# A change to a kernel

A Trainium2 kernel in raw Bass. Each change is traced through the code before it is run; then its result is given, and at the end why.

## The inputs

From the reference program:

~~~python
kernel_name = 'mk_metaformer_d1_conv_nhwc256_r4_6f48cd'
~~~

The reference program's inputs, by name, type and shape:

~~~text
x: float32 [2, 128, 16, 64]
L0_conv_t_norm: float32 [6, 64]
L0_conv_t_Win: float32 [6, 64, 296]
L0_conv_t_cw: float32 [6, 4, 160]
L0_conv_t_cb: float32 [6, 160]
L0_conv_t_dtb: float32 [6, 8]
L0_conv_t_Alog: float32 [6, 8]
L0_conv_t_D: float32 [6, 8]
L0_conv_t_gn: float32 [6, 128]
L0_conv_t_Wout: float32 [6, 128, 64]
L0_conv_b_norm: float32 [6, 64]
L0_conv_b_Win: float32 [6, 64, 296]
L0_conv_b_cw: float32 [6, 4, 160]
L0_conv_b_cb: float32 [6, 160]
L0_conv_b_dtb: float32 [6, 8]
L0_conv_b_Alog: float32 [6, 8]
L0_conv_b_D: float32 [6, 8]
L0_conv_b_gn: float32 [6, 128]
L0_conv_b_Wout: float32 [6, 128, 64]
L0_ffn_gate_w: float32 [64, 16]
L0_ffn_gate_b: float32 [16]
L0_ffn_w1: float32 [16, 64, 128]
L0_ffn_w2: float32 [16, 64, 128]
L0_ffn_w3: float32 [16, 128, 64]
~~~

## The kernel

This version passes the check below. Parts that the changes do not touch are left out, as marked.

~~~python
from contextlib import ExitStack
import concourse.bass as bass
from concourse import mybir
ALU = mybir.AluOpType
ACT = mybir.ActivationFunctionType
AX = mybir.AxisListType
# ... lines 7 to 12 stand in the diff
NPAIR = TOK // P
NL = 6
DIN = 128
NST = 16
HEADS = 8
HD = DIN // HEADS
DCONV = 4
CONVD = DIN + 2 * NST
PROJ = 2 * DIN + 2 * NST + HEADS
SEQ = (128, 16)
QS = (P // SEQ[0], P // SEQ[1])
BANDS = 16
E = 16
# ... lines 26 to 32 stand in the diff
R_BLK = R_TOP
FAR = -30000.0
CK = 512
NCK = TOK // CK
W_C0 = 0
# ... lines 38 to 44 stand in the diff
W_ALL = W_NA + HEADS
def build(nc, a, out, n_layers=NL):
    with ExitStack() as ctx:
        def sb(name, shape, dt=F32):
            return ctx.enter_context(nc.sbuf_tensor(name, shape, dt))
        def sem(name):
            return ctx.enter_context(nc.semaphore(name))
        bank = [ctx.enter_context(nc.psum_tensor(f"bank{i}", [P, CK], F32)) for i in range(8)]
        ident = sb("ident", [P, P])
        identb = sb("identb", [P, P], BF16)
        tri = [sb("tri_time", [P, P]), sb("tri_bands", [P, P])]
        mean64 = sb("mean64", [P, P])
        ones3 = sb("ones3", [P, P], BF16)
        target = [sb(f"target{u}", [P, BH, P], BF16) for u in range(2)]
# ... lines 59 to 66 stand in the diff
        wide = [(SEQ[s] + DCONV - 1) * QS[s] for s in range(2)]
        h_pad = [sb(f"h_pad{s}", [P, NPAIR, wide[s]]) for s in range(2)]
# ... lines 69 to 74 stand in the diff
        dta_log = sb("dta_log", [P, NPAIR * BH])
        rest = sb("rest", [P, NPAIR * BH])
        parts = sb("parts", [P, NPAIR, R_TOP], BF16)
        cum_t = sb("cum_t", [P, NPAIR, P], BF16)
        sig = sb("sig", [P, NBATCH * CONVD])
        sigz = sb("sigz", [P, NBATCH * P])
        xbc = [sb(f"xbc{u}", [P, NBATCH, CONVD]) for u in range(2)]
        z_all = sb("z_all", [P, NPAIR, NBATCH, P])
        bt = [sb(f"bt{u}", [2 * QUAD, P]) for u in range(2)]
        ct = [sb(f"ct{u}", [2 * QUAD, P]) for u in range(2)]
        gm = [sb(f"gm{u}", [P, NBATCH, P]) for u in range(2)]
# ... lines 86 to 91 left out
        on = [sb(f"on{u}", [P, P]) for u in range(2)]
# ... lines 93 to 97 left out
        s_ld = sem("x_loaded")
        s_wld = sem("weights_loaded")
        s_const = sem("constants_made")
        s_wd = sem("weights_made")
        s_bld = sem("bias_rows_placed")
        s_ln = sem("norm_step")
        s_tp = sem("norm_transposed")
        s_x0 = sem("x0_ready")
        win_raw = z_all[:].rearrange("p a b c -> p (a b c)")[:, 0:2 * NL * PROJ].rearrange(
            "p (s l n) -> p s l n", s=2, l=NL)
        cw_raw = em[0][:].rearrange("p a b c -> p (a b c)")[:, 0:2 * NL * CONVD].rearrange(
            "p (s l n) -> p s l n", s=2, l=NL)
        cw_raw2 = em[1][:].rearrange("p a b c -> p (a b c)")[:, 0:2 * NL * CONVD].rearrange(
            "p (s l n) -> p s l n", s=2, l=NL)
        wout_raw = rstd[:, 0:2 * NL * C].rearrange("p (s l n) -> p s l n", s=2, l=NL)
        small = sb("small", [P, 2, NL, 2])
        hd_raw = sb("hd_raw", [P, 2, NL, 2, HEADS])
        cb_raw = sb("cb_raw", [2 * NL * CONVD // 16, 16])
        cb_rest = sb("cb_rest", [2 * NL * CONVD // 16, 16])
        cb_part = sb("cb_part", [2 * NL * CONVD // 16, NPART, 16], BF16)
        CBROWS = NL * CONVD // 16
        names = ("t", "b")
# ... lines 120 to 131 stand in the diff
            "cum_hi", "cum_rest", "cum_mid", "cum_lo", "parts_transposed", "cum_t_ready"))
        s_wcur = sem("current_weights")
        s_st = [sem("slot0_staged"), sem("slot1_staged")]
        s_tg = [sem("target0_staged"), sem("target1_staged")]
        s_proj, s_zp, s_sg, s_sgz, s_xbc, s_z, s_bt, s_btc, s_g, s_gm = (sem(n) for n in (
            "projected", "z_projected", "sigmoid_step", "sigmoid_z_step", "xbc_ready", "z_ready", "bc_transposed",
            "bc_copied", "g_ready", "gm_ready"))
        s_seg, s_exp, s_m, s_xdt, s_xd, s_y, s_yg = (sem(n) for n in (
            "seg_ready", "exp_done", "m_ready", "xdt_ready", "xd_ready", "y_ready", "y_gated"))
        s_ysq, s_o, s_ss, s_rr, s_on, s_x = (sem(n) for n in (
            "y_squared", "o_ready", "ss_ready", "r_step", "o_normed", "x_updated"))
        s_xs, s_mx, s_rx = (sem(n) for n in ("x_squared", "x_mean_square", "rx_step"))
# ... lines 144 to 159 left out
        s_out = sem("out_stored")
        s_ew = sem("expert_weights_loaded")
        s_bt2, s_x1, s_gate, s_mix, s_prob = (sem(n) for n in (
            "conv_transposed", "x1_ready", "gate_ready", "mix_step", "prob_exp"))
        s_xq, s_h12, s_sil, s_hid, s_eo, s_acc = (sem(n) for n in (
# ... lines 165 to 167 left out
        def hcols(s, j):
            return h_pad[s][:].rearrange("p j v -> p (j v)")[:, bass.ds(j * wide[s], wide[s])]
        def part(r):
            return parts[:, :, BH * r:BH * (r + 1)]
        def lhs(s, ap, first):
            return ap[:, QS[s] * first:QS[s] * first + P]
# ... lines 174 to 191 left out
        def h_done(g):
            return NCK + NPAIR * g
# ... lines 194 to 199 left out
        def _(sp):
# ... lines 201 to 203 left out
            for s, nm in enumerate(names):
                for d in range(2):
                    rows = slice(C * d, C * d + C)
                    sp.dma_start(win_raw[rows, s], a[f"{nm}_Win"].rearrange("l c n -> c l n")).then_inc(s_wld, 16)
                    sp.dma_start(small[rows, s, :, 0:1], a[f"{nm}_norm"].rearrange("l (c o) -> c l o", o=1),
                                 allow_slow_non_contiguous=True).then_inc(s_wld, 16)
                    sp.dma_start(cw_raw[rows, s], a[f"{nm}_cw"][:, d, :].partition_broadcast(C)).then_inc(s_wld, 16)
                    sp.dma_start(cw_raw2[rows, s], a[f"{nm}_cw"][:, 2 + d, :].partition_broadcast(C)).then_inc(s_wld, 16)
                sp.dma_start(small[:, s, :, 1:2], a[f"{nm}_gn"].rearrange("l (c o) -> c l o", o=1),
                                 allow_slow_non_contiguous=True).then_inc(s_wld, 16)
# ... lines 214 to 228 stand in the diff
                    def stage_in(m, u, first):
                        j = 2 * m + u
                        if not first:
                            sp.wait_ge(s_zp, NPAIR * g + j - 1)
                        for b in range(2):
                            src = hcols(s, j)[C * b:C * b + C, :]
                            sp.dma_start(slot[s][u][b][0:C, :], src).then_inc(s_st[u], 16)
                            sp.dma_start(slot[s][u][b][C:P, 0:wide[s] - QS[s]], src[:, QS[s]:wide[s]]).then_inc(s_st[u], 16)
                    def target_in(m, u, first):
                        j = 2 * m + u
                        if first and u == 0:
                            sp.wait_ge(s_ct, 2 * g + 2)
                        if not first:
                            sp.wait_ge(s_seg, 4 * (NPAIR * g + j - 1))
                        for r in range(NPART):
                            sp.dma_start(target[u][R_ONE + r:R_ONE + r + 1, :, :],
                                         cum_t[BH * r:BH * (r + 1), bass.ds(j, 1), :].rearrange("h o t -> h (o t)")
                                         ).then_inc(s_tg[u], 16)
# ... lines 247 to 252 stand in the diff
                        for u in range(2):
                            stage_in(m, u, False)
                            target_in(m, u, False)
            sp.wait_ge(s_x, NPAIR * 2 * n_layers)
            sp.wait_ge(s_h, h_done(2 * n_layers))
            for b in range(2):
                rows = slice(C * b, C * b + C)
                sp.dma_start(w1s[rows], a["w1"].rearrange("e c h -> c e h")).then_inc(s_ew, 16)
                sp.dma_start(w2s[rows], a["w2"].rearrange("e c h -> c e h")).then_inc(s_ew, 16)
                sp.dma_start(gate_w[rows, b, :], a["gate_w"]).then_inc(s_ew, 16)
            sp.dma_start(w3s, a["w3"].rearrange("e h c -> h e c")).then_inc(s_ew, 16)
            sp.dma_start(gate_b[:], a["gate_b"].partition_broadcast(P)).then_inc(s_ew, 16)
            sp.wait_ge(s_acc, N_ACC)
# ... lines 266 to 268 left out
            sp.wait_ge(s_out, 16 * NBATCH)
        @block.gpsimd
        def _(pool):
            made = [0]
            def const(ins):
                made[0] += 1
                ins.then_inc(s_const, 1)
                pool.wait_ge(s_const, made[0])
# ... lines 277 to 294 left out
            for u in range(2):
                const(pool.memset(target[u][:], 0.0))
                v = target[u][0:R_TOP]
                for r in range(NPART):
                    const(pool.affine_select(out=v, in_=v, compare_op=ALU.not_equal, fill=-1.0, base=-BH * r,
                                             pattern=[[-1, BH], [0, P]], channel_multiplier=1))
                v = target[u][R_BLK:P].rearrange("p h (k t) -> p h k t", k=NBLK)
                const(pool.affine_select(out=v, in_=v, compare_op=ALU.is_ge, fill=FAR, base=0,
                                         pattern=[[0, BH], [1, NBLK], [0, P // NBLK]], channel_multiplier=-1))
            const(pool.memset(cum_t[:], 0.0))
            v = cum_t[R_BLK:P].rearrange("p h (k t) -> p h k t", k=NBLK)
            const(pool.affine_select(out=v, in_=v, compare_op=ALU.not_equal, fill=1.0, base=0,
                                     pattern=[[0, NPAIR], [-1, NBLK], [0, P // NBLK]], channel_multiplier=1))
            const(pool.memset(eps6[:], 1e-6))
            const(pool.memset(eps5[:], 1e-5))
            const(pool.memset(mean_y[:], 1.0 / DIN))
# ... lines 311 to 316 stand in the diff
                const(pool.memset(h_pad[s][:], 0.0))
            const(pool.memset(gate_w[:], 0.0))
# ... lines 319 to 335 stand in the diff
                        pool.wait_ge(s_xbc, n + 1)
                        if not first:
                            pool.wait_ge(s_y, n - 1)
                        for b in range(NBATCH):
                            for r in range(2):
                                ins = pool.tensor_tensor(
                                    out=xdt[u][:, b, :, r, HD * r:HD * (r + 1)],
                                    in0=xbc[u][:, b, 0:DIN].rearrange("p (k r d) -> p k r d", r=2, d=HD)[:, :, r, :],
                                    in1=dtl[:, bass.ds(BH * j, BH)].rearrange(
                                        "p (b k r) -> p b k r", b=NBATCH, r=2)[:, b, :, r:r + 1]
                                        .to_broadcast([P, HEADS // 2, HD]),
                                    op=ALU.mult)
                        ins.then_inc(s_xdt, 1)
                        pool.tensor_tensor(
# ... lines 350 to 352 left out
                            op=ALU.mult).then_inc(s_xd, 1)
                    def add_x(m, u, first):
                        n, j = NPAIR * g + 2 * m + u, 2 * m + u
                        pool.wait_ge(s_on, n + 1)
                        pool.tensor_tensor(out=x_out(s, j), in0=of_tile(on[u][:]), in1=x_from(s, j),
                                           op=ALU.add).then_inc(s_x, 1)
                    def norm_x(m, u):
                        n, j = NPAIR * g + 2 * m + u, 2 * m + u
                        pool.wait_ge(s_rx, 2 * n + 2)
                        pool.tensor_tensor(out=h_out(s, j), in0=x_out(s, j), in1=of_tile(rx[u][:]),
                                           op=ALU.mult).then_inc(s_h, 1)
# ... lines 364 to 378 left out
        def _(pe):
            pe.wait_ge(s_const, N_CONST)
            def to_features(done, tiles, count):
                for j in range(NPAIR):
                    t = pe.transpose(bank[j // 4][:, P * (j % 4):P * (j % 4) + P], tiles(j), ident[:])
# ... lines 384 to 387 left out
            for c in range(NCK):
                pe.wait_ge(s_sq, c + 1)
                pe.matmul(bank[c][:], mean64[:], sq[:, CK * c:CK * (c + 1)],
                          start=True, stop=True).then_inc(s_ms, 1)
            with pe.Fori(0, n_layers) as layer:
# ... lines 393 to 405 stand in the diff
                        if not first:
                            pe.wait_ge(s_xbc, n)
                        for b in range(2):
                            src = slot[s][u][b][:]
                            o = bank[0][:, CONVD * b:CONVD * (b + 1)]
                            pe.matmul(o, ones3[:], bcur[s][:], start=True, stop=False, skip_group_check=True)
                            pe.matmul(o, lhs(s, src, 0), w[:, W_C0:W_C0 + CONVD], start=False,
                                      stop=False, skip_group_check=True)
# ... lines 414 to 421 stand in the diff
                        mm.then_inc(s_zp, 1)
                    def turn_bc(m, u, first):
                        n = NPAIR * g + 2 * m + u
                        pe.wait_ge(s_xbc, n + 1)
                        if not first:
                            pe.wait_ge(s_gm, n)
                        for k in range(2):
                            for b in range(2):
                                row = QUAD * (2 * k + b)
                                t = pe.matmul(bank[4][row:row + NST, 0:P],
# ... lines 432 to 443 stand in the diff
                        n = NPAIR * g + 2 * m + u
                        b, hh = q // 2, q % 2
                        if q == 0:
                            pe.wait_ge(s_tg[u], 16 * NPART * ((NPAIR // 2) * g + m + 1))
                        if not first:
                            pe.wait_ge(s_exp, 4 * n + q - 1)
                        tile = cum_t[:, bass.ds(2 * m + u, 1), :].rearrange("p o t -> p (o t)")
                        h0 = HEADS * b + 4 * hh
                        pe.matmul(bank[2 + hh][:], tile, target[u][:, h0:h0 + 4, :].rearrange("p h t -> p (h t)"),
                                  start=True, stop=True).then_inc(s_seg, 1)
                    def mix_states(m, u, first, second):
                        n = NPAIR * g + 2 * m + u
                        pe.wait_ge(s_xd, n + 1)
# ... lines 457 to 460 left out
                        for b in range(2):
                            pe.matmul(bank[5][:, P * b:P * (b + 1)], xd[u][:, b, :], ident[:], start=True,
                                      stop=False, skip_group_check=True)
                            pe.wait_ge(s_m, 4 * n + 2 * b + 2)
                            for r in range(2):
                                for k in range(HEADS // 2):
                                    mm = pe.matmul(bank[5][QUAD * k:QUAD * (k + 1), P * b:P * (b + 1)],
# ... lines 468 to 478 stand in the diff
                        mm.then_inc(s_o, 1)
                        pe.wait_ge(s_ysq, n + 1)
                        if not first:
                            pe.wait_ge(s_rr, 2 * n - 1)
                        for b in range(2):
                            mm = pe.matmul(bank[7][C * b:C * (b + 1), 0:P], mean_y[:], ysq[u][:, b, :],
                                           start=True, stop=True)
                        mm.then_inc(s_ss, 1)
# ... lines 487 to 493 left out
                    def step(m, u, j=None):
                        nxt = (m + (u + 1) // 2, (u + 1) % 2)
                        prv = (m + (u - 1) // 2, (u - 1) % 2)
# ... lines 497 to 521 stand in the diff
                    pe.wait_ge(s_lo, g + 1)
                    for i in range(2):
                        ptb = bank[6 + i][:].bitcast(BF16)
                        for k in range(NPAIR // 2):
                            t = pe.transpose(ptb[0:R_TOP, P * k:P * (k + 1)], parts[:, NPAIR // 2 * i + k, :],
# ... lines 527 to 533 stand in the diff
                        step(m, 0)
                        step(m, 1)
                    for j in range(NPAIR - 2, NPAIR + 2):
                        step(j // 2, j % 2, j)
            pe.wait_ge(s_x, NPAIR * 2 * n_layers)
            to_features(s_bt2, lambda j: x_io[0][:, P * j:P * j + P], 0)
            pe.wait_ge(s_x1, NCK)
# ... lines 541 to 543 left out
            for j in range(NPAIR):
                if j % 4 == 0:
                    pe.wait_ge(s_x0, NCK + j // 4 + 1)
                mm = pe.matmul(bank[4][:, NBATCH * E * j:NBATCH * E * (j + 1)], x_io[1][:, P * j:P * j + P],
                               gate_w[:].rearrange("p b e -> p (b e)"), start=True, stop=True)
            mm.then_inc(s_gate, 1)
            pe.wait_ge(s_mix, MIX_STEPS)
            with pe.Fori(0, NCK) as q:
                base = NSTEP * q
                def expert_in(i):
# ... lines 554 to 558 left out
                    rows = slice(C * b, C * b + C)
# ... lines 560 to 562 left out
                def expert_out(i):
# ... lines 564 to 567 left out
                    for t in range(4):
                        mm = pe.matmul(bank[6 + i % 2][:, C * t:C * (t + 1)], hid[i % 3][:, P * t:P * (t + 1)],
                                       w3s[:, e, :], start=True, stop=True)
                    mm.then_inc(s_eo, 1)
# ... lines 572 to 578 left out
        def _(act):
            def norm_scalar(k, eps):
# ... lines 581 to 583 left out
                act.activation(stat2[:], stat2[:], ACT.Ln, bias=eps[:], scale=1.0 / C).then_inc(s_ln, 1)
# ... lines 585 to 587 left out
            act.wait_ge(s_const, N_CONST)
            act.wait_ge(s_wld, 16 * N_WDMA)
            act.activation(hd_raw[:, :, :, 1, :], hd_raw[:, :, :, 1, :], ACT.Exp).then_inc(s_ea, 1)
            norm_scalar(0, eps6)
            act.wait_ge(s_x0, NCK)
            for c in range(NCK):
                act.activation(sq[:, CK * c:CK * (c + 1)], x_io[0][:, CK * c:CK * (c + 1)],
                               ACT.Square).then_inc(s_sq, 1)
            for c in range(NCK):
                act.wait_ge(s_ms, c + 1)
                act.activation(rstd[:, CK * c:CK * (c + 1)], bank[c][:], ACT.Ln,
                               bias=eps6[:]).then_inc(s_lnv, 1)
            for c in range(NCK):
                act.wait_ge(s_lnv, c + 1)
                r = rstd[:, CK * c:CK * (c + 1)]
                act.activation(r, r, ACT.Exp, scale=-0.5).then_inc(s_rstd, 1)
# ... lines 604 to 615 stand in the diff
                        act.activation(t, t, ACT.Ln, bias=1.0).then_inc(sg, 1)
                        act.wait_ge(sg, 3 * n + 2)
                        act.activation(t, t, ACT.Exp, scale=-1.0).then_inc(sg, 1)
                    def gate_x(m, u, first):
                        n = NPAIR * g + 2 * m + u
                        act.wait_ge(s_proj, n + 1)
                        if not first:
                            act.wait_ge(s_xbc, n)
                        sigmoid(sig[:], bank[0][:, 0:NBATCH * CONVD], s_sg, n)
                    def gate_z(m, u, first):
                        n = NPAIR * g + 2 * m + u
                        act.wait_ge(s_zp, n + 1)
                        if not first:
                            act.wait_ge(s_z, n)
                        sigmoid(sigz[:], bank[1][:, 0:NBATCH * P], s_sgz, n)
                    def copy_bc(m, u):
                        act.wait_ge(s_bt, NPAIR * g + 2 * m + u + 1)
                        act.activation(bt[u][:], bank[4][0:2 * QUAD, 0:P], ACT.Copy).then_inc(s_btc, 1)
                        act.activation(ct[u][:], bank[4][2 * QUAD:P, 0:P], ACT.Copy).then_inc(s_btc, 1)
# ... lines 635 to 647 left out
                    def root(t, src, sg, n):
                        act.activation(t, src, ACT.Ln, bias=eps6[:]).then_inc(sg, 1)
                        act.wait_ge(sg, 2 * n + 1)
                        act.activation(t, t, ACT.Exp, scale=-0.5).then_inc(sg, 1)
                    def norm_y(m, u, first):
                        n = NPAIR * g + 2 * m + u
                        act.wait_ge(s_ss, n + 1)
                        if not first:
                            act.wait_ge(s_on, n - 1)
                        root(rr[u][:], bank[7][:, 0:P], s_rr, n)
                    def square_x(m, u, first):
                        n, j = NPAIR * g + 2 * m + u, 2 * m + u
                        act.wait_ge(s_x, n + 1)
# ... lines 661 to 663 left out
                    def norm_x(m, u, first):
                        n = NPAIR * g + 2 * m + u
                        act.wait_ge(s_mx, n + 1)
                        if not first:
                            act.wait_ge(s_h, NCK + n - 1)
                        root(rx[u][:], bank[5][:, 2 * P:3 * P], s_rx, n)
                    def step(m, u, j=None):
                        nxt = (m + (u + 1) // 2, (u + 1) % 2)
                        prv = (m + (u - 1) // 2, (u - 1) % 2)
# ... lines 673 to 697 stand in the diff
                                   bank[5][:, 0:NPAIR * BH].rearrange("p (j k) -> p j k", k=BH),
                                   ACT.Copy).then_inc(s_hi, 1)
                    gate_z(0, 0, True)
                    act.wait_ge(s_pt, 2 * g + 1)
                    act.activation(cum_t[0:R_TOP, 0:NPAIR // 2, :].rearrange("p j t -> p (j t)"),
                                   bank[6][:].bitcast(BF16)[0:R_TOP, :], ACT.Copy).then_inc(s_ct, 1)
# ... lines 704 to 714 left out
            act.wait_ge(s_x0, 2 * NCK)
            act.wait_ge(s_mix, MIX_STEPS)
            with act.Fori(0, NCK) as q:
                base = NSTEP * q
                act.wait_ge(s_acc, base)
                act.activation(xq, x_io[1][:, bass.ds(CK * q, CK)], ACT.Copy).then_inc(s_xq, 1)
# ... lines 721 to 726 left out
        def _(dve):
# ... lines 728 to 732 left out
            def norm_vector(k):
                dve.tensor_reduce(stat[:], xi, AX.X, ALU.add).then_inc(s_ln, 1)
                dve.wait_ge(s_ln, LN_STEPS * k + 1)
                dve.tensor_scalar(stat[:], stat[:], 1.0 / C, None, ALU.mult).then_inc(s_ln, 1)
                dve.wait_ge(s_ln, LN_STEPS * k + 2)
                dve.tensor_tensor(tm, xi, spread(stat[:], C), ALU.subtract).then_inc(s_ln, 1)
                dve.wait_ge(s_ln, LN_STEPS * k + 4)
                dve.tensor_reduce(stat2[:], sq2, AX.X, ALU.add).then_inc(s_ln, 1)
                dve.wait_ge(s_ln, LN_STEPS * k + 7)
                dve.tensor_tensor(tm, tm, spread(stat2[:], C), ALU.mult).then_inc(s_ln, 1)
            def from_banks(k, dst):
                for c in range(NCK):
                    dve.wait_ge(s_tp, NCK * k + c + 1)
                    dve.tensor_copy(dst[:, CK * c:CK * (c + 1)], bank[c][:]).then_inc(s_x0, 1)
            dve.wait_ge(s_const, N_CONST)
            dve.wait_ge(s_wld, 16 * N_WDMA)
            made = [0]
            def link(ins):
                made[0] += 1
                ins.then_inc(s_wd, 1)
                dve.wait_ge(s_wd, made[0])
            link(dve.tensor_copy(cb_part[:, 0, :], cb_raw[:]))
            link(dve.tensor_tensor(cb_rest[:], cb_raw[:], cb_part[:, 0, :], ALU.subtract))
            link(dve.tensor_copy(cb_part[:, 1, :], cb_rest[:]))
            link(dve.tensor_tensor(cb_part[:, 2, :], cb_rest[:], cb_part[:, 1, :], ALU.subtract))
# ... lines 758 to 780 stand in the diff
            norm_vector(0)
            from_banks(0, x_io[0])
            for c in range(NCK):
                dve.wait_ge(s_rstd, c + 1)
                cs = slice(CK * c, CK * (c + 1))
                dve.tensor_tensor(h_pad[0][:, 4 * c:4 * (c + 1), wide[0] - P:], in_tiles(0, x_io[0][:, cs]),
                                  in_tiles(0, rstd[:, cs]), ALU.mult).then_inc(s_h, 1)
            with dve.Fori(0, n_layers) as layer:
# ... lines 789 to 805 stand in the diff
                        n = NPAIR * g + 2 * m + u
                        if not first:
                            dve.wait_ge(s_xd, n - 1)
                        dve.wait_ge(s_sg, 3 * n + 3)
                        dve.tensor_tensor(xbc[u][:].rearrange("p b c -> p (b c)"), sig[:], bank[0][:, 0:NBATCH * CONVD],
                                          ALU.mult).then_inc(s_xbc, 1)
                    def gate_z(m, u):
                        n, j = NPAIR * g + 2 * m + u, 2 * m + u
                        dve.wait_ge(s_sgz, 3 * n + 3)
                        dve.tensor_tensor(z_all[:, bass.ds(j, 1), :, :].rearrange("p o b t -> p (o b t)"), sigz[:],
                                          bank[1][:, 0:NBATCH * P], ALU.mult).then_inc(s_z, 1)
# ... lines 817 to 823 stand in the diff
                        n, b, hh = NPAIR * g + 2 * m + u, q // 2, q % 2
                        dve.wait_ge(s_exp, 4 * n + q + 1)
                        if q == 0:
                            dve.wait_ge(s_gm, n + 1)
                        e = em[u][:, b, 4 * hh:4 * hh + 4, :]
                        dve.scalar_tensor_tensor(out=e, in0=e, scalar=1.0,
                                                 in1=gm[u][:, b:b + 1, :].to_broadcast([P, 4, P]),
                                                 op0=ALU.min, op1=ALU.mult).then_inc(s_m, 1)
                    def gate_y(m, u, first):
                        n, j = NPAIR * g + 2 * m + u, 2 * m + u
                        dve.wait_ge(s_y, n + 1)
                        dve.wait_ge(s_z, n + 1)
                        if not first:
                            dve.wait_ge(s_ss, n - 1)
                        dve.tensor_tensor(yg[u][:], bank[5][:, 0:2 * P].rearrange("p (b t) -> p b t", b=2),
                                          z_all[:, bass.ds(j, 1), :, :].rearrange("p o b t -> p (o b) t"),
                                          ALU.mult).then_inc(s_yg, 1)
                    def norm_out(m, u, first):
                        n = NPAIR * g + 2 * m + u
                        dve.wait_ge(s_o, n + 1)
                        dve.wait_ge(s_rr, 2 * n + 2)
                        if not first:
                            dve.wait_ge(s_x, n - 1)
                        dve.tensor_tensor(on[u][:], bank[6][:, 0:P], rr[u][:], ALU.mult).then_inc(s_on, 1)
                    def step(m, u, j=None):
                        nxt = (m + (u + 1) // 2, (u + 1) % 2)
# ... lines 850 to 861 stand in the diff
                            weigh(m, u, 3)
# ... lines 863 to 870 stand in the diff
                    r3 = rest[:].rearrange("p (j k) -> p j k", k=BH)
                    dve.tensor_tensor(r3, cum, part(0), ALU.subtract).then_inc(s_rest, 1)
                    dve.wait_ge(s_rest, g + 1)
# ... lines 874 to 876 left out
                    gate_z(0, 0)
                    dve.wait_ge(s_pt, 2 * g + 2)
                    dve.tensor_copy(cum_t[0:R_TOP, NPAIR // 2:, :].rearrange("p j t -> p (j t)"),
                                    bank[7][:].bitcast(BF16)[0:R_TOP, :]).then_inc(s_ct, 1)
# ... lines 881 to 888 left out
            for c in range(NCK):
                dve.wait_ge(s_bt2, c + 1)
                v = x_in[:].rearrange("p j b c -> p (j b c)")[:, CK * c:CK * (c + 1)]
                dve.tensor_tensor(v, bank[c][:], v, ALU.add).then_inc(s_x1, 1)
            dve.wait_ge(s_x1, NCK)
# ... lines 894 to 896 left out
            def mixed(ins):
                made2[0] += 1
                ins.then_inc(s_mix, 1)
# ... lines 900 to 928 left out
            with dve.Fori(0, NCK) as q:
# ... lines 930 to 935 left out
                def accumulate(i):
# ... lines 937 to 940 left out
                    for t in range(4):
                        v = x_in[:, bass.ds(4 * q + t, 1), b, :].rearrange("p o c -> p (o c)")
                        ins = dve.scalar_tensor_tensor(
# ... lines 944 to 946 left out
                    ins.then_inc(s_acc, 1)
# ... lines 948 to 971 left out
~~~

## The check

Each version is built for the chip and then run in the instruction-level simulator with its race detector on. The run must end, and the outputs must be finite and agree with the reference within bounds. A version can fail by a data race, a semaphore race, a deadlock, NaN or inf, wrong values, a read of memory that it has not written, or a refusal by the build. The simulator fills memory that was never written with NaN and refuses most reads of bytes that still belong to an earlier tile.

## Change 1, to the kernel above

~~~diff
--- before.py
+++ after.py
@@ -7,6 +7,7 @@
 F32 = mybir.dt.float32
 BF16 = mybir.dt.bfloat16
 P = 128
+QUAD = 32
 NBATCH = 2
 C = 64
 TOK = 2048
@@ -26,7 +27,6 @@
 HID = 128
 BH = NBATCH * HEADS
 NPART = 3
-QUAD = 32
 NBLK = 32
 R_ONE = NPART * BH
 R_TOP = P - NBLK
@@ -38,7 +38,7 @@
 W_C1 = W_C0 + CONVD
 W_Z = W_C1 + CONVD
 W_DT = W_Z + DIN
-W_OUT = W_DT + BH
+W_OUT = W_DT + QUAD
 W_D = W_OUT + C
 W_DTB = W_D + DIN
 W_NA = W_DTB + HEADS
@@ -59,8 +59,8 @@
         eps6 = sb("eps6", [P, 1])
         eps5 = sb("eps5", [P, 1])
         mean_y = sb("mean_y", [P, C])
-        wall = sb("wall", [P, NL, 2, W_ALL])
-        ball = sb("ball", [P, 2, NL, CONVD], BF16)
+        wall = sb("wall", [P, NL + 1, 2, W_ALL])
+        ball = sb("ball", [P, 2, NL + 1, CONVD], BF16)
         wcur = [sb(f"wcur{s}", [P, W_ALL]) for s in range(2)]
         bcur = [sb(f"bcur{s}", [P, CONVD], BF16) for s in range(2)]
         x_io = [sb("x_time_in", [P, TOK]), sb("x_bands_in", [P, TOK])]
@@ -69,6 +69,7 @@
         slot = [[[sb(f"slot{s}{u}{b}", [P, wide[s]]) for b in range(2)] for u in range(2)] for s in range(2)]
         sq = sb("sq", [P, TOK])
         rstd = sb("rstd", [P, TOK])
+        dtf = sb("dtf", [P, CK])
         dtv = sb("dtv", [P, NPAIR * BH])
         dta = sb("dta", [P, NPAIR * BH])
         dtl = sb("dtl", [P, NPAIR * BH])
@@ -120,12 +121,13 @@
         N_WDMA = 28
         WD_CB = 4
         WD_ALL = 34
-        N_CONST = 52
+        N_CONST = 53
         LN_STEPS = 8
         MIX_STEPS = 24
         s_ea = sem("exp_a_log")
         s_sq, s_ms, s_lnv, s_rstd, s_h = (sem(n) for n in (
             "squares", "mean_squares", "log_var", "rstd_ready", "h_ready"))
+        s_dtf, s_dtt = sem("dt_copied"), sem("dt_transposed")
         s_dtp, s_v, s_abs, s_e, s_l, s_dt, s_dta, s_cum = (sem(n) for n in (
             "dt_projected", "dt_biased", "dt_abs", "dt_exp", "dt_log1p", "dt_ready", "dta_ready", "cum_ready"))
         s_hi, s_rest, s_mid, s_lo, s_pt, s_ct = (sem(n) for n in (
@@ -214,15 +216,23 @@
                 sp.dma_start(wout_raw[:, s], a[f"{nm}_Wout"].rearrange("l c n -> c l n")).then_inc(s_wld, 16)
                 sp.dma_start(hd_raw[:, s, :, 0, :], a[f"{nm}_D"].partition_broadcast(P)).then_inc(s_wld, 16)
                 sp.dma_start(hd_raw[:, s, :, 1, :], a[f"{nm}_Alog"].partition_broadcast(P)).then_inc(s_wld, 16)
-                sp.dma_start(wall[:, :, s, W_DTB:W_DTB + HEADS], a[f"{nm}_dtb"].partition_broadcast(P)).then_inc(s_wld, 16)
+                sp.dma_start(wall[:, 0:NL, s, W_DTB:W_DTB + HEADS], a[f"{nm}_dtb"].partition_broadcast(P)).then_inc(s_wld, 16)
                 sp.dma_start(cb_raw[CBROWS * s:CBROWS * (s + 1), :],
                              a[f"{nm}_cb"].rearrange("l n -> (l n)").rearrange("(p f) -> p f", f=16)).then_inc(s_wld, 16)
             sp.wait_ge(s_wd, WD_CB)
             sp.wait_ge(s_const, N_CONST)
-            brow = ball[:].rearrange("p s l n -> p (s l n)")
             for r in range(NPART):
-                sp.dma_start(brow[r:r + 1, :].rearrange("o (p f) -> o p f", f=16),
-                             cb_part[:, r, :]).then_inc(s_bld, 16)
+                for s in range(2):
+                    sp.dma_start(ball[r:r + 1, s, 0:NL, :].rearrange("o l n -> o (l n)").rearrange(
+                        "o (p f) -> o p f", f=16), cb_part[CBROWS * s:CBROWS * (s + 1), r, :]).then_inc(s_bld, 16)
+            def weights_in(s, layer):
+                sp.dma_start(wcur[s][:], wall[:, bass.ds(layer, 1), s, :].rearrange("p l n -> p (l n)")
+                             ).then_inc(s_wcur, 16)
+                sp.dma_start(bcur[s][:], ball[:, s, bass.ds(layer, 1), :].rearrange("p l n -> p (l n)")
+                             ).then_inc(s_wcur, 16)
+            sp.wait_ge(s_wd, WD_ALL)
+            sp.wait_ge(s_bld, 16 * 2 * NPART)
+            weights_in(0, 0)
             with sp.Fori(0, n_layers) as layer:
                 for s in range(2):
                     g = 2 * layer + s
@@ -247,6 +257,7 @@
                     sp.wait_ge(s_h, h_done(g))
                     stage_in(0, 0, True)
                     stage_in(0, 1, True)
+                    weights_in(1 - s, layer + s)
                     target_in(0, 0, True)
                     target_in(0, 1, True)
                     with sp.Fori(1, NPAIR // 2) as m:
@@ -311,6 +322,7 @@
             for u in range(2):
                 const(pool.memset(xdt[u][:], 0.0))
             const(pool.memset(ball[:], 0.0))
+            const(pool.memset(wall[:, NL, 0, :], 0.0))
             const(pool.memset(parts[:], 0.0))
             const(pool.memset(parts[:, :, R_ONE:R_ONE + NPART], 1.0))
             for s in range(2):
@@ -319,17 +331,10 @@
             const(pool.iota(rank[:], pattern=[[-1, E]], base=E, channel_multiplier=0,
                             allow_small_or_imprecise_dtypes=True))
             assert made[0] == N_CONST
-            pool.wait_ge(s_wd, WD_ALL)
-            pool.wait_ge(s_bld, 16 * NPART)
             with pool.Fori(0, n_layers) as layer:
                 for s in range(2):
                     g = 2 * layer + s
-                    pool.wait_ge(s_x, NPAIR * g)
-                    pool.tensor_copy(wcur[s][:], wall[:, bass.ds(layer, 1), s, :].rearrange("p l n -> p (l n)")
-                                     ).then_inc(s_wcur, 1)
-                    pool.tensor_copy(bcur[s][:], ball[:, s, bass.ds(layer, 1), :].rearrange("p l n -> p (l n)")
-                                     ).then_inc(s_wcur, 1)
-                    pool.wait_ge(s_wcur, 2 * g + 2)
+                    pool.wait_ge(s_wcur, 32 * (g + 1))
                     pool.wait_ge(s_dt, g + 1)
                     def x_dt(m, u, first):
                         j, n = 2 * m + u, NPAIR * g + 2 * m + u
@@ -393,13 +398,16 @@
                 for s in range(2):
                     g = 2 * layer + s
                     w = wcur[s]
-                    pe.wait_ge(s_wcur, 2 * g + 2)
-                    for j in range(NPAIR):
-                        if j == 0:
-                            pe.wait_ge(s_h, h_done(g))
-                        mm = pe.matmul(bank[4][:, BH * j:BH * (j + 1)], lhs(s, hcols(s, j), DCONV - 1),
-                                       w[:, W_DT:W_DT + BH], start=True, stop=True)
+                    pe.wait_ge(s_wcur, 32 * (g + 1))
+                    pe.wait_ge(s_h, h_done(g))
+                    for c in range(NCK):
+                        mm = pe.matmul(bank[4][QUAD * c:QUAD * (c + 1), :], w[:, W_DT:W_DT + QUAD],
+                                       h_pad[s][:, 4 * c:4 * (c + 1), wide[s] - P:], start=True, stop=True)
                     mm.then_inc(s_dtp, 1)
+                    pe.wait_ge(s_dtf, g + 1)
+                    for t in range(4):
+                        tr = pe.transpose(bank[4][:, P * t:P * (t + 1)], dtf[:, P * t:P * (t + 1)], ident[:])
+                    tr.then_inc(s_dtt, 1)
                     def project(m, u, first):
                         n = NPAIR * g + 2 * m + u
                         pe.wait_ge(s_st[u], 64 * ((NPAIR // 2) * g + m + 1))
@@ -414,8 +422,10 @@
                             mm = pe.matmul(o, lhs(s, src, 2), w[:, W_C1:W_C1 + CONVD],
                                            start=False, stop=True, skip_group_check=True)
                         mm.then_inc(s_proj, 1)
-                        if not first:
-                            pe.wait_ge(s_gm, n)
+                    def project_z(m, u, first):
+                        n = NPAIR * g + 2 * m + u
+                        if not first:
+                            pe.wait_ge(s_z, n)
                         for b in range(2):
                             mm = pe.matmul(bank[1][:, P * b:P * (b + 1)], w[C:P, W_Z:W_Z + DIN],
                                            lhs(s, slot[s][u][b][C:P], 2), start=True, stop=True)
@@ -432,12 +442,13 @@
                                               xbc[u][:, b, DIN + NST * k:DIN + NST * (k + 1)], ident[:],
                                               start=True, stop=True)
                         t.then_inc(s_bt, 1)
-                    def b_dot_c(m, u):
+                    def b_dot_c(m, u, late):
                         pe.wait_ge(s_btc, 2 * (NPAIR * g + 2 * m + u) + 2)
-                        pe.wait_ge(s_z, NPAIR * g + 2 * m + u + 1)
+                        if late:
+                            pe.wait_ge(s_on, NPAIR * g + 2 * m + u - 2)
                         for b in range(2):
                             rows = slice(QUAD * b, QUAD * b + NST)
-                            mm = pe.matmul(bank[(4, 1)[b]][:, 2 * P:3 * P], bt[u][rows, :], ct[u][rows, :],
+                            mm = pe.matmul(bank[(4, 6)[b]][:, 2 * P:3 * P], bt[u][rows, :], ct[u][rows, :],
                                            start=True, stop=True)
                         mm.then_inc(s_g, 1)
                     def decays(m, u, q, first):
@@ -468,11 +479,12 @@
                                                    xdt[u][:, b, k, r, :], em[u][:, b, 2 * k + r, :],
                                                    start=False, stop=(r == 1), skip_group_check=True)
                         mm.then_inc(s_y, 1)
-                    def project_out(m, u, first):
+                    def project_out(m, u, first, last):
                         n = NPAIR * g + 2 * m + u
                         pe.wait_ge(s_yg, n + 1)
                         if not first:
                             pe.wait_ge(s_on, n)
+                        pe.wait_ge(s_gm, NPAIR * (g + 1) if last else n + 3)
                         for b in range(2):
                             mm = pe.matmul(bank[6][C * b:C * (b + 1), 0:P], w[:, W_OUT:W_OUT + C], yg[u][:, b, :],
                                            start=True, stop=True)
@@ -497,25 +509,29 @@
                         pr2 = (m - 1, u)
                         has_next = j is None or j + 1 < NPAIR
                         here = j is None or 0 <= j < NPAIR
-                        if j is None or j >= 2:
-                            project_out(*pr2, j is not None and j - 2 < 1)
+                        if has_next and j == 0:
+                            project(*nxt, False)
                         if here:
                             decays(m, u, 0, j == 0)
                             decays(m, u, 1, j == 0)
-                        if has_next:
-                            project(*nxt, j is not None and j + 1 < 1)
+                        if j is None or j >= 2:
+                            project_out(*pr2, j is not None and j - 2 < 1, j is not None and j >= NPAIR)
+                        if has_next and j != 0:
+                            project(*nxt, False)
                         if here:
                             decays(m, u, 2, False)
                             decays(m, u, 3, False)
                         if j is None or 1 <= j <= NPAIR:
                             mix_states(*prv, j is not None and j - 1 < 1, j is None or j >= 3)
                         if has_next:
-                            turn_bc(*nxt, j is not None and j + 1 < 1)
+                            turn_bc(*nxt, False)
+                            project_z(*nxt, False)
                         if j is None or j >= 2:
                             mean_x(*pr2, j is None or j <= NPAIR)
                         if has_next:
-                            b_dot_c(*nxt)
+                            b_dot_c(*nxt, j is None or j >= 2)
                     project(0, 0, True)
+                    project_z(0, 0, True)
                     pe.wait_ge(s_dta, g + 1)
                     pe.matmul(bank[5][:, 0:NPAIR * BH], tri[s][:], dta_log[:],
                               start=True, stop=True).then_inc(s_cum, 1)
@@ -527,7 +543,8 @@
                                              identb[:])
                         t.then_inc(s_pt, 1)
                     turn_bc(0, 0, True)
-                    b_dot_c(0, 0)
+                    pe.wait_ge(s_ct, 2 * (g + 1))
+                    b_dot_c(0, 0, False)
                     for j in range(4):
                         step(j // 2, j % 2, j)
                     with pe.Fori(2, NPAIR // 2 - 1) as m:
@@ -604,12 +621,14 @@
             with act.Fori(0, n_layers) as layer:
                 for s in range(2):
                     g = 2 * layer + s
+                    act.wait_ge(s_dtp, g + 1)
+                    act.activation(dtf[:], bank[4][:], ACT.Copy).then_inc(s_dtf, 1)
                     act.wait_ge(s_v, g + 1)
                     act.activation(dta[:], dtv[:], ACT.Abs).then_inc(s_abs, 1)
                     act.wait_ge(s_abs, g + 1)
                     act.activation(dta[:], dta[:], ACT.Exp, scale=-1.0).then_inc(s_e, 1)
                     act.wait_ge(s_e, g + 1)
-                    act.activation(dtl[:], dta[:], ACT.Ln, bias=1.0).then_inc(s_l, 1)
+                    act.activation(dta[:], dta[:], ACT.Ln, bias=1.0).then_inc(s_l, 1)
                     def sigmoid(t, src, sg, n):
                         act.activation(t, src, ACT.Exp, scale=-1.0).then_inc(sg, 1)
                         act.wait_ge(sg, 3 * n + 1)
@@ -673,25 +692,28 @@
                         pr2 = (m - 1, u)
                         has_next = j is None or j + 1 < NPAIR
                         here = j is None or 0 <= j < NPAIR
-                        if j is None or j >= 2:
-                            norm_y(*pr2, j is not None and j - 2 < 2)
+                        if j == 0:
+                            gate_x(*nxt, False)
                         if here:
                             exps(m, u, 0, j is not None and j < 2)
                             exps(m, u, 1, j is not None and j < 2)
-                        if has_next:
-                            gate_x(*nxt, j is not None and j + 1 < 1)
+                        if j is None or j >= 2:
+                            norm_y(*pr2, j is not None and j - 2 < 2)
+                        if has_next and j != 0:
+                            gate_x(*nxt, False)
                         if j is None or j >= 2:
                             square_x(*pr2, j is not None and j - 2 < 2)
                         if here:
                             exps(m, u, 2, j is not None and j < 2)
                             exps(m, u, 3, j is not None and j < 2)
                         if has_next:
-                            gate_z(*nxt, j is not None and j + 1 < 1)
                             copy_bc(*nxt)
                         if j is None or 1 <= j <= NPAIR:
                             squares(*prv, j is not None and j - 1 < 2)
                         if j is None or j >= 2:
                             norm_x(*pr2, j is not None and j - 2 < 2)
+                        if has_next:
+                            gate_z(*nxt, False)
                     gate_x(0, 0, True)
                     act.wait_ge(s_cum, g + 1)
                     act.activation(part(0),
@@ -758,23 +780,23 @@
             for s in range(2):
                 wn = win_raw[:, s]
                 link(dve.tensor_tensor(wn, wn, small[:, s, :, 0:1].to_broadcast([P, NL, PROJ]), ALU.mult))
-                link(dve.tensor_tensor(wall[:, :, s, W_C0:W_C0 + CONVD], wn[:, :, DIN:DIN + CONVD], cw_raw[:, s],
+                link(dve.tensor_tensor(wall[:, 0:NL, s, W_C0:W_C0 + CONVD], wn[:, :, DIN:DIN + CONVD], cw_raw[:, s],
                                        ALU.mult))
-                link(dve.tensor_tensor(wall[:, :, s, W_C1:W_C1 + CONVD], wn[:, :, DIN:DIN + CONVD], cw_raw2[:, s],
+                link(dve.tensor_tensor(wall[:, 0:NL, s, W_C1:W_C1 + CONVD], wn[:, :, DIN:DIN + CONVD], cw_raw2[:, s],
                                        ALU.mult))
-                link(dve.memset(wall[:, :, s, W_C1 + CONVD:W_DT + BH], 0.0))
-                link(dve.tensor_copy(wall[C:P, :, s, W_C1 + CONVD:W_DT], wn[C:P, :, 0:DIN]))
+                link(dve.memset(wall[:, 0:NL, s, W_Z:W_OUT], 0.0))
+                link(dve.tensor_copy(wall[C:P, 0:NL, s, W_C1 + CONVD:W_DT], wn[C:P, :, 0:DIN]))
                 for b in range(2):
-                    link(dve.tensor_copy(wall[C * b:C * (b + 1), :, s, W_DT + HEADS * b:W_DT + HEADS * (b + 1)],
+                    link(dve.tensor_copy(wall[C * b:C * (b + 1), 0:NL, s, W_DT + HEADS * b:W_DT + HEADS * (b + 1)],
                                          wn[C * b:C * (b + 1), :, DIN + CONVD:PROJ]))
-                link(dve.tensor_tensor(wall[:, :, s, W_OUT:W_OUT + C], wout_raw[:, s],
+                link(dve.tensor_tensor(wall[:, 0:NL, s, W_OUT:W_OUT + C], wout_raw[:, s],
                                        small[:, s, :, 1:2].to_broadcast([P, NL, C]), ALU.mult))
                 for i in range(NL):
                     link(dve.tensor_copy(
                         wall[:, i, s, W_D:W_D + DIN].rearrange("p (h d) -> p h d", h=HEADS),
                         hd_raw[:, s, i, 0, :].rearrange("p (h o) -> p h o", o=1).to_broadcast([P, HEADS, HD])))
                 dve.wait_ge(s_ea, 1)
-                link(dve.tensor_scalar(wall[:, :, s, W_NA:W_NA + HEADS], hd_raw[:, s, :, 1, :], -1.0, None,
+                link(dve.tensor_scalar(wall[:, 0:NL, s, W_NA:W_NA + HEADS], hd_raw[:, s, :, 1, :], -1.0, None,
                                        ALU.mult))
             assert made[0] == WD_ALL
             dve.wait_ge(s_ld, 16 * NBATCH)
@@ -789,17 +811,24 @@
                 for s in range(2):
                     g = 2 * layer + s
                     w = wcur[s]
-                    dve.wait_ge(s_dtp, g + 1)
+                    dve.wait_ge(s_dtt, g + 1)
                     def per_head(col):
-                        return w[:, col:col + HEADS].rearrange("p (o h) -> p o h", o=1).to_broadcast(
-                            [P, NPAIR * NBATCH, HEADS])
+                        return w[:, col:col + HEADS].rearrange("p (o q h) -> p o q h", o=1, q=1).to_broadcast(
+                            [P, NPAIR, NBATCH, HEADS])
                     def heads(t):
-                        return t[:, 0:NPAIR * BH].rearrange("p (t h) -> p t h", h=HEADS)
-                    dve.wait_ge(s_wcur, 2 * g + 2)
-                    dve.tensor_tensor(heads(dtv), heads(bank[4]), per_head(W_DTB), ALU.add).then_inc(s_v, 1)
+                        return t[:].rearrange("p (t b h) -> p t b h", b=NBATCH, h=HEADS)
+                    def block_of(ap, t):
+                        return ap[:, NCK * BH * t:NCK * BH * (t + 1)].rearrange("p (c k) -> p c k", k=BH)
+                    dve.wait_ge(s_wcur, 32 * (g + 1))
+                    cols = bank[4][:].rearrange("p (t k) -> p t k", k=QUAD)[:, :, 0:BH].rearrange(
+                        "p t (b h) -> p t b h", h=HEADS)
+                    dve.tensor_tensor(heads(dtv), cols, per_head(W_DTB), ALU.add).then_inc(s_v, 1)
                     dve.wait_ge(s_l, g + 1)
-                    dve.scalar_tensor_tensor(out=dtl[:], in0=dtv[:], scalar=0.0, in1=dtl[:], op0=ALU.max,
-                                             op1=ALU.add).then_inc(s_dt, 1)
+                    for t in range(NPAIR // NCK):
+                        ins = dve.scalar_tensor_tensor(
+                            out=dtl[:].rearrange("p (c t k) -> p c t k", c=NCK, k=BH)[:, :, t, :],
+                            in0=block_of(dtv, t), scalar=0.0, in1=block_of(dta, t), op0=ALU.max, op1=ALU.add)
+                    ins.then_inc(s_dt, 1)
                     dve.wait_ge(s_dt, g + 1)
                     dve.tensor_tensor(heads(dta_log), heads(dtl), per_head(W_NA), ALU.mult).then_inc(s_dta, 1)
                     def gate_x(m, u, first):
@@ -817,7 +846,7 @@
                     def mask(m, u):
                         dve.wait_ge(s_g, NPAIR * g + 2 * m + u + 1)
                         for b in range(2):
-                            ins = dve.tensor_tensor(gm[u][:, b, :], bank[(4, 1)[b]][:, 2 * P:3 * P], tri[s][:],
+                            ins = dve.tensor_tensor(gm[u][:, b, :], bank[(4, 6)[b]][:, 2 * P:3 * P], tri[s][:],
                                                     ALU.mult)
                         ins.then_inc(s_gm, 1)
                     def weigh(m, u, q):
@@ -850,12 +879,14 @@
                         prv = (m + (u - 1) // 2, (u - 1) % 2)
                         has_next = j is None or j + 1 < NPAIR
                         here = j is None or 0 <= j < NPAIR
-                        if j is None or j >= 2:
-                            norm_out(m - 1, u, j is not None and j - 2 < 2)
+                        if j == 0:
+                            gate_x(*nxt, True)
                         if here:
                             weigh(m, u, 0)
                             weigh(m, u, 1)
-                        if has_next:
+                        if j is None or j >= 2:
+                            norm_out(m - 1, u, j is not None and j - 2 < 2)
+                        if has_next and j != 0:
                             gate_x(*nxt, j is not None and j + 1 < 2)
                         if here:
                             weigh(m, u, 2)
@@ -863,8 +894,8 @@
                         if j is None or 1 <= j <= NPAIR:
                             gate_y(*prv, j is not None and j - 1 < 2)
                         if has_next:
+                            mask(*nxt)
                             gate_z(*nxt)
-                            mask(*nxt)
                     gate_x(0, 0, True)
                     dve.wait_ge(s_hi, g + 1)
                     cum = bank[5][:, 0:NPAIR * BH].rearrange("p (j k) -> p j k", k=BH)
~~~

### Trace

1. Hunks in order.
- Constants: `QUAD` is moved up; `W_OUT = W_DT + QUAD`, so W_DT owns 32 columns and W_ALL is 160+160+128+32+64+128+8+8 = 688.
- `wall` and `ball` gain a layer NL; `dtf` [128, 512] fp32 is new; N_CONST is 53; `s_dtf` and `s_dtt` are new.
- SP: bias rows in 2*NPART DMAs; `weights_in` fills `wcur[s]` and `bcur[s]` by two DMAs on `s_wcur`, once before the loop and once per g.
- Pool: memset of `wall[:, NL, 0, :]`; weight copies and three waits removed.
- PE: dt is projected feature-major into bank 4 and transposed; `project_z` is split off; the b=1 half of `b_dot_c` moves from bank 1 to bank 6; `project_out` gains a wait; steps are reordered.
- ACT: copies bank 4 to `dtf`, takes Ln in place in `dta`, reorders steps.
- DVE: wall slices 0:NL, new dt indexing, bank 6 in `mask`, reordered steps.

2. Constants and coverage. The one added `const` accounts for 52 to 53. The DVE links stay 4 + 2*15 = 34 = WD_ALL. For layers 0..5, C0 and C1 are written, W_Z..W_OUT is zeroed, then Z, DT, OUT, D and NA are filled, with DTB by DMA. Columns DT+16..DT+31 are zero from `wall[:, 0:NL, s, W_Z:W_OUT]`. The largest read is layer+s = 6 with buffer 0 (s=1, layer 5), and `wall[:, NL, 0, :]` is memset for it; `ball` is wholly memset. No unwritten read and no index out of bounds.

3. Bias rows. Each DMA moves 60 rows of 16 = 960 = 6*160 elements, matching `ball[r:r+1, s, 0:NL, :]`. SP waits `s_const >= N_CONST` first, so the memset precedes, and `s_bld >= 96` covers all six. This closes. The space total cannot be formed, as many buffers are left out; growth is roughly 9 KiB per partition.

4. dt path, values. For c = 0..3 PE writes bank 4 partitions 32c..32c+31, M=32, K=128, N=512, from tiles 4c..4c+3; output starts 0/32/64/96 are legal column tiles. The slice start `wide[s] - P` is 3*QS, the same as the old `lhs(..., DCONV - 1)`. ACT copies the bank, and transpose t puts tile 4c+t, feature k, at column 128t+32c+k. The DVE view `(t k)` with k=32 enumerates 4t+c, so `dtv` is in order (t, c). `block_of(.., t)` takes 64 elements as (c, k) and writes `dtl` at (4c+t)*16. With t=1, c=2: block 6 goes to tile 9, which is correct. `dta` is elementwise in dtv's order.

5. dt path, order. PE to ACT by `s_dtp`, ACT to PE by `s_dtf`, PE to DVE by `s_dtt`. Could `turn_bc(0, 0)` hit bank 4 while DVE reads it? It waits `s_xbc`, which DVE increments after the `dtv` add. At the next g, `pe.wait_ge(s_h, h_done(g))` drains the earlier pipeline. No collision. The operands lie in SBUF and PSUM on engines that may read them, with at most one PSUM tensor input in the DVE add.

6. Bank 6 sharing. In step j `project_out` handles n=j-2 and waits `s_gm >= n+3` = j+1, so mask(j) has finished reading bank 6. At the tail NPAIR*(g+1) is exactly the total. `b_dot_c` for tile j+1 waits `s_on >= j-1`, so `norm_out(j-2)` has read its columns. At j=0 and j=1 no `project_out` has yet run in this g, and `turn_bc` waits `s_gm` so the previous mask is over. The first `b_dot_c(0, 0, False)` follows `s_ct >= 2*(g+1)`, so ACT has left bank 6. `project_out` after the row-tile-32 matmul follows that matmul's mask. No collision.

7. Bank 1 and deadlock. `project_z` of j+1 waits `s_z >= j+1`, i.e. `gate_z(j)` at the end of DVE step j-1, which follows ACT `gate_z(j)` at the end of ACT step j-1, behind `norm_x(j-3)` and PE `mean_x(j-3)`, all in earlier steps. In step j, `norm_out(j-2)` needs `norm_y(j-2)`, which needs `project_out(j-2)`, which needs mask(j) and `gate_y(j-2)` of step j-1. For j=0, `project(1)` needs `s_xbc >= 1`, given by `gate_x(0, 0, True)`. SP's stage for j+1 waits for z of tile j-1, projected in step j-2. No cycle.

8. Buffer reuse of `wcur`. At g, SP writes `wcur[1-s]`, last used at g-1. It has waited `s_h >= h_done(g)`, which follows the last matmuls and Pool products of g-1. The bytes being replaced are free. For g=0, `wcur[1]` has no earlier reader.

9. The counter `s_wcur`. `weights_in(0, 0)` issues two DMAs of +16 before the loop. Consumers at g=0 run `wait_ge(s_wcur, 32 * (g + 1))` = 32 on PE, Pool and DVE. At g=0 SP then runs `sp.wait_ge(s_h, h_done(g))` with h_done(0)=NCK=4, two stage-ins with `first` True (no wait), and `weights_in(1 - s, layer + s)`: two more DMAs of +16 on the same semaphore. Does any SP wait between the pairs imply that the first pair landed?

10. The four `s_h` increments come from the DVE product of `x_io[0]` and `rstd` before its Fori; they do not depend on `wcur`. The `s_wd` and `s_bld` waits precede the first `weights_in`. SP itself never waits `s_wcur`. So four DMAs can be in flight on one semaphore while three engines wait for 32. The Trainium skill's DMA page says completion is not FIFO per issuing engine and that two in-flight DMAs sharing a semaphore let a wait pass on the later one's early increments. Thus 32 can be met partly by layer-buffer 1's increments before `wcur[0]` has landed.

11. Does it close for later g? At g=1, `h_done(1)` = 20 proves that the weights of g=0 landed, since PE consumed them. The pair for g=1 was issued during g=0, and no wait of SP on `s_wcur` stands before the pair for g=2 is issued. By contrast, `stage_in` uses `s_st[u]` per slot and waits `s_zp`, which proves the same slot's previous DMAs were consumed; `s_tg[u]` is likewise separated per target. The new counter lacks both guards.

12. Weighing. The dt layout, bank 6, the step order and the spare layer close by quoted lines. The one open fault is `s_wcur`: increments of successive weight pairs are unordered against the waits at 32*(g+1), on the first trip. In simulated time the first pair probably lands long before the second is issued, so values may be right, but a detector working from ordering should object. The forecast is a semaphore race; what could spare it is a detector that takes one queue's DMAs as completing in order.

Verdict before the run: it fails with a semaphore race (chance of passing: 30 in 100).

### Result

The version failed with a semaphore race.

~~~text
SemaphoreRace: SP (I-122) increments semaphore 130:current_weights from 32 to 48 and is not ordered after Pool (I-623)'s wait for it >= 32, which can be met by SP (I-92) (incremented it to 16), SP (I-93) (incremented it to 32) and also by SP (I-93) (incremented it to 32) and this update: on hardware the wait may pass after either.
~~~

## Trying a fix

Steps 9 to 11 found this: SP (I-122) is an increment from the loop's `weights_in`, I-92 and I-93 are the first pair, and Pool (I-623) waits for 32. SP must wait for every earlier pair before issuing the next; one wait there covers PE, Pool and DVE.

~~~diff
--- before.py
+++ after.py
@@ -258,4 +258,5 @@
                     stage_in(0, 0, True)
                     stage_in(0, 1, True)
+                    sp.wait_ge(s_wcur, 32 * (g + 1))
                     weights_in(1 - s, layer + s)
                     target_in(0, 0, True)
~~~

At trip g, g + 1 pairs have been issued, so 32 * (g + 1) counts them all and is reachable without another engine. Each new pair is then ordered after the increments that the consumers' waits counted. SP adds no cycle, since this wait rests only on DMAs already issued. The last pair has no consumer. What remains is a second fault in the reordered steps or the shared bank 6, which the early stop may have hidden. Chance of passing: 82 in 100.

The patched version passed the check.

In the simulator the run confirms the cure for every trip, though the patched version was not run on a chip. It keeps the prefetch and gives up two weight pairs in flight together; SP also holds the first `target_in` calls until the earlier pair lands. "SP must wait for every earlier pair" is too strong: a semaphore per weight buffer would also separate them, since `s_h` guards each buffer's reuse.

## Why change 1 failed

An increment that a wait did not count is safe when ordered after that wait or after the increments it counted. The Trainium skill's DMA page supplies the reason: a later DMA's early engine increments can fill the count. Before the change, Pool made the copies itself and waited `2 * g + 2` before going on.

On a chip, PE, DVE or Pool could start with stale `wcur[0]` or `bcur[0]` bytes; not run.

The trace in hindsight. Steps 9 and 10 decided it. The message shows only the first trip, while the patched version guards every g.

Step 11 has a false reason: it says that `h_done(1)` = 20 proves that the weights of g=0 landed because PE consumed them, but by step 10 PE's wait for 32 can pass before `wcur[0]` has landed, so PE's use of it proves nothing. Step 8's "The bytes being replaced are free" leaves something out: it argues that the buffer's readers are done, but not why the earlier pair's write into it has landed. In the patched version the added wait shows that too. The forecast rests on neither sentence.

The patched version keeps the dt path, the bank 6 sharing, the step order and the spare layer, so its pass supports steps 2 to 8 in the simulator. Steps 6 and 7 lean partly on left-out lines of `mix_states`, `mean_x` and `squares`.

To carry over. When successive batches of DMAs raise one semaphore, check that the issuing queue, before it issues the next batch, waits for the earlier batch's full count or for something that follows every consumer's wait for it.
